# A change to a kernel

A Trainium2 kernel in raw Bass. Each change is traced through the code before it is run; then its result is given, and at the end why.

## The reference

~~~python
import numpy as np
import jax
import jax.numpy as jnp
def _softmax(x, axis=-1):
    return jax.nn.softmax(x, axis=axis)
def _gelu(x):
    return jax.nn.gelu(x, approximate=True)
def _silu(x):
    return jax.nn.silu(x)
def _sigmoid(x):
    return jax.nn.sigmoid(x)
def _layernorm(x, axis=-1, eps=1e-05):
    m = jnp.mean(x, axis=axis, keepdims=True)
    v = jnp.var(x, axis=axis, keepdims=True)
    return (x - m) / jnp.sqrt(v + eps)
def _scatter_add(tgt, idx, src, axis=0):
    return tgt.at[idx].add(src)
def _segment_sum(src, seg, n):
    return jax.ops.segment_sum(src, seg, n)
kernel_name = 'mk_macaron_d1_jaxref_r8_df53ac'
def setup_inputs(seed: int=0):
    np.random.seed(seed)
    _w = jnp.asarray
    def _L0_attn_setup():
        import jax, jax.numpy as jnp
        import numpy as np
        B, T, D, H = (64, 64, 128, 128)
        key = jax.random.key(seed)
        k1, k2, k3 = jax.random.split(key, 3)
        scale = 0.02
        return {'x': jax.random.normal(k1, (B, T, D), dtype=jnp.float32), 'Wi': jax.random.normal(k2, (H, D), dtype=jnp.float32) * scale, 'bi': jnp.zeros((H,), dtype=jnp.float32), 'Wh': jax.random.normal(k3, (H, H), dtype=jnp.float32) * scale, 'bh': jnp.zeros((H,), dtype=jnp.float32)}
    _L0_attn_in = _L0_attn_setup()
    def _L0_ffn_setup():
        import jax, jax.numpy as jnp
        import numpy as np
        B, T, D, E = (4, 128, 128, 8)
        HD = 4 * D
        key = jax.random.key(seed)
        k1, k2, k3, k4 = jax.random.split(key, 4)
        std = 0.5 * D ** (-0.5)
        bound = 3.0 ** 0.5 * std
        x = jax.random.normal(k1, (B, T, D), dtype=jnp.float32)
        router_w = jax.random.normal(k2, (E, D), dtype=jnp.float32) * 0.02
        expert_fc = jax.random.uniform(k3, (E, D, HD), dtype=jnp.float32, minval=-bound, maxval=bound)
        expert_proj = jax.random.normal(k4, (E, D, HD), dtype=jnp.float32) * 0.02
        return {'x': x, 'router_w': router_w, 'expert_fc': expert_fc, 'expert_proj': expert_proj}
    _L0_ffn_in = _L0_ffn_setup()
    _d = {'L0_attn_x': _L0_attn_in['x'], 'L0_attn_Wi': _L0_attn_in['Wi'], 'L0_attn_bi': _L0_attn_in['bi'], 'L0_attn_Wh': _L0_attn_in['Wh'], 'L0_attn_bh': _L0_attn_in['bh'], 'L0_ffn_router_w': _L0_ffn_in['router_w'], 'L0_ffn_expert_fc': _L0_ffn_in['expert_fc'], 'L0_ffn_expert_proj': _L0_ffn_in['expert_proj']}
    _x0 = _d['L0_attn_x']
    _d['L0_attn_x'] = jax.random.normal(jax.random.fold_in(jax.random.key(seed), 1), (16, 512, 128), dtype=_x0.dtype)
    del _x0
    return _d
def reference(L0_attn_x, L0_attn_Wi, L0_attn_bi, L0_attn_Wh, L0_attn_bh, L0_ffn_router_w, L0_ffn_expert_fc, L0_ffn_expert_proj):
    def _L0_attn_ref(x, Wi, bi, Wh, bh):
        import jax, jax.numpy as jnp
        import numpy as np
        B, T, D, H = (64, 64, 128, 128)
        xi = jnp.einsum('btd,hd->bth', x, Wi) + bi
        def step(h, xt):
            h_new = jnp.tanh(xt + h @ Wh.T + bh)
            return (h_new, h_new)
        h0 = jnp.zeros((x.shape[0], Wh.shape[0]), dtype=x.dtype)
        _, hs = jax.lax.scan(step, h0, jnp.swapaxes(xi, 0, 1))
        return jnp.swapaxes(hs, 0, 1)
    def _L0_ffn_ref(x, router_w, expert_fc, expert_proj):
        import jax, jax.numpy as jnp
        import numpy as np
        B, T, D, E = (4, 128, 128, 8)
        HD = 4 * D
        logits = jnp.einsum('btd,ed->bte', x, router_w)
        probs = jax.nn.softmax(logits, axis=-1)
        expert_ids = jnp.argmax(probs, axis=-1)
        mask = jax.nn.one_hot(expert_ids, E, dtype=x.dtype)
        h = jnp.einsum('btd,edh->ebth', x, expert_fc)
        h = jnp.square(jax.nn.relu(h))
        out_e = jnp.einsum('ebth,edh->ebtd', h, expert_proj)
        output = jnp.einsum('ebtd,bte->btd', out_e, mask)
        return output
    x = L0_attn_x
    x = x + 0.5 * _L0_ffn_ref(_layernorm(x, axis=-1), L0_ffn_router_w, L0_ffn_expert_fc, L0_ffn_expert_proj)
    x = x + _L0_attn_ref(_layernorm(x, axis=-1), L0_attn_Wi, L0_attn_bi, L0_attn_Wh, L0_attn_bh)
    x = x + 0.5 * _L0_ffn_ref(_layernorm(x, axis=-1), L0_ffn_router_w, L0_ffn_expert_fc, L0_ffn_expert_proj)
    return x
_drawn_inputs = setup_inputs
def setup_inputs(seed=0):
    import zlib
    import numpy as np
    out = dict(_drawn_inputs(seed))
    spreads = {'L0_attn_bi': (0.0, 0.1), 'L0_attn_bh': (0.0, 0.1)}
    factors = {}
    for name, (base, spread) in spreads.items():
        noise = np.random.default_rng([zlib.crc32(name.encode()), seed]).standard_normal(out[name].shape)
        drawn = base * np.exp(spread * noise) if base else spread * noise
        out[name] = jnp.asarray(drawn.astype(out[name].dtype))
    for name, factor in factors.items():
        out[name] = (out[name] * factor).astype(out[name].dtype)
    return out
~~~

## The kernel

This version passes the check below. Parts that the changes do not touch are left out, as marked.

~~~python
from contextlib import ExitStack
import concourse.bass as bass
from concourse import mybir
F32 = mybir.dt.float32
BF16 = mybir.dt.bfloat16
I32 = mybir.dt.int32
U32 = mybir.dt.uint32
ALU = mybir.AluOpType
ACT = mybir.ActivationFunctionType
AX_X = mybir.AxisListType.X
P = 128
EPS = 1e-5
B, T, D, E, HD = 16, 512, 128, 8, 512
HC = HD // P
TH = P // B
UNIT = 32
UR = UNIT * B // P
NU = T // UNIT
NT = NU * UR
BEAT = 4
FIRST = [2, 2, 3, 3, 4, 1, 1]
MIDDLE = [1, 1, 1, 1, 1, 1, 1, 1, 1, 1, 2, 1, 1, 1, 1]
SECOND = [1, 1, 2, 1, 1, 2, 2, 2, 1, 1, 1, 1]
W = 2 * D + 2
XN, XR, IDX, EXP = 0, D, 2 * D, 2 * D + 1
REACH = NT * P + P
DUMMY = E * REACH // P
TILES2 = NT + E - 1
RING = 12
ZRING = 4
BACK = 3
JMAX = UR * max(FIRST + MIDDLE + SECOND)
SMAX = JMAX + E - 1
ARRIVE = [5.5, 9.5, 9.8, 26, 27, 28, 30, 31, 36, 37, 42, 43, 48, 49, 54, 55]
BULK = [(24, "rows", 6), (24.1, "rows", 7), (31, "rows", 8), (31.1, "rows", 9), (38, "rows", 10),
        (38.1, "rows", 11), (42, "rows", 12), (42.1, "rows", 13), (49, "rows", 14), (49.1, "rows", 15),
        (64, "dummy", 0)]
PR = {"proj": 11.298, "first": 1.608, "second": -16.845, "mid": -13.374, "due": 7.859, "gather": 4.938, "dve": 0.612, "act": 0.108, "pe": 1.786, "tile": 2.11, "chain": 0.734, "land": 1.11, "load": 5.527}
TURNS = ("turn", "turn2", "hadd", "proj")
class Route:
    def __init__(self, index, second, u0, nu):
        self.index, self.second, self.u0, self.nu = index, second, u0, nu
        self.units = range(u0, u0 + nu)
        self.n0, self.J = u0 * UR, nu * UR
        self.S = self.J + E - 1
        self.lo = self.hi = 0
        self.last = second and u0 + nu == NU
class Middle:
    def __init__(self, index, u0, nu):
        self.index, self.u0, self.nu = index, u0, nu
        self.units = range(u0, u0 + nu)
        self.n0, self.J = u0 * UR, nu * UR
class Beat:
    def __init__(self, at):
        self.at, self.tile, self.steps, self.turns, self.pe, self.dve = at, None, [], [], [], []
def lay_out():
    routes, u = [], 0
    for nu in FIRST:
        routes.append(Route(len(routes), False, u, nu))
        u += nu
    u = 0
    for nu in SECOND:
        r = Route(len(routes), True, u, nu)
        r.lo = max(r.n0 - (E - 1), 0)
        r.hi = TILES2 if r.last else r.n0 + r.J
        u += nu
        routes.append(r)
# ... lines 68 to 72 left out
def plan(routes, middles):
    TILE, Z, CHAIN, TANH = PR["tile"], 0.22, PR["chain"], 0.19
    ROW, LAND, LOAD, ROOT = 1.70, PR["land"], PR["load"], 0.7
    STATS, NORM, TURN, HALF = 1.25, 1.1, 0.45, 0.9
# ... lines 77 to 79 left out
    on_act = {"turn": 0.65, "turn2": 0.65, "proj": 0.65}
    first = [r for r in routes if not r.second]
    second = [r for r in routes if r.second]
    def routing(r):
        n = range(r.J // 4)
        out = [("hadd", r, i) for i in n] if r.second else []
        out += [("stats", r, i) for i in n] + [("root", r)]
        for i in n:
            out += [("norm", r, i), ("turn", r, i)]
            if i:
                out.append(("logits", r, i - 1))
        out += [("logits", r, n[-1]), ("pick", r), ("rank", r)]
        return out + ([("place", r), ("list", r, 0), ("list", r, 1)] if r.second else [("slots", r, 0), ("slots", r, 1), ("experts", r)])
    def middle(m):
        out = []
        for i in range(m.nu):
            out += [("add", m.u0 + i), ("mstats", m, i)]
        out.append(("mroot", m))
        for i in range(m.nu):
            out += [("mnorm", m, i), ("turn2", m.u0 + i), ("xi", m.u0 + i), ("bias", m.u0 + i)]
        return out
    beats, pool_order, sp_items, order = [], [], [], []
    pool_wait, pool_free = [], 0.0
    jobs = [[-9.0, [("weights",)]], [0.0, routing(first[0])], [PR["proj"], [("proj", i) for i in range(E)]]]
    jobs += [[1.0 + PR["first"] * r.u0, routing(r)] for r in first[1:]]
    now, dve_at, act_at, t = 0.0, 6.0, 6.0, 0
    scattered, landed, gathered, done = {}, {}, {}, {}
    tiles1 = [(r, k) for r in first for k in range(r.S)]
    at1 = at2 = 0
    stores_left = {r.index: r.S for r in first}
    lg_owner, lg_free = None, 0.0
    given = set()
    last_stage = dict(zip(second[1:], second))
    def pool_until(limit):
        nonlocal pool_free
        while pool_wait:
            start = max(pool_free, min(p[0] for p in pool_wait))
            if start >= limit:
                return
            p = min((p for p in pool_wait if p[0] <= start), key=lambda p: p[1])
            pool_wait.remove(p)
            pool_free = start + p[4]
            pool_order.append(p[2])
            p[3](pool_free)
    def rows_landed(r):
        return lambda at: scattered.setdefault(r.index, []).append(at + LAND)
    def ready(r):
        rows = scattered.get(r.index, [])
        if len(rows) < r.J + int(r.last):
            return None
        known = done.get(("list", r, 1) if r.second else ("experts", r))
        return None if known is None else max(rows + [known])
    def possible(piece, b):
        what, key = piece[0], piece[-1] if len(piece) == 1 else piece[1]
        at = lambda *p: done.get(p)
        if what == "weights":
            return 7.0
        if what in TURNS and ("weights",) not in done:
            return None
        if what == "place" and key.u0:
            return None if ("list", last_stage[key], 1) not in done else at("rank", key)
        if what == "stats":
            if not key.second:
                return ARRIVE[key.u0 + piece[2]]
            return max(at("hadd", key, i) for i in range(key.J // 4))
        if what in ("norm", "mnorm"):
# ... lines 146 to 160 left out
        if what in ("slots", "place"):
# ... lines 162 to 165 left out
        if what == "turn2":
            if key >= ZRING and ("xi", key - ZRING) not in done:
                return None
            m = next(m for m in middles if key in m.units)
# ... lines 170 to 172 left out
        if what == "xi":
            return None if key >= 2 and t - len(b.steps) < UNIT * (key - 1) else at("turn2", key)
        return 0.0
    while at1 < len(tiles1) or at2 < TILES2 or t < T or jobs or pool_wait:
        b = Beat(len(beats))
        choice = None
        if at1 < len(tiles1):
            a = ready(tiles1[at1][0])
            if a is not None and now >= a + LOAD:
                choice = tiles1[at1]
        if choice is None and at2 < TILES2:
            a = ready(next(r for r in second if r.last or at2 < r.hi - (E - 1)))
            if a is not None and now >= a + LOAD + 0.5:
                choice = (None, at2)
        if choice is not None and len(order) >= RING and landed.get(len(order) - RING, 1e9) > now:
            choice = None
        if choice is not None:
# ... lines 190 to 193 left out
            b.tile = len(order)
            order.append((now, choice))
        while t < T and len(b.steps) < BEAT and done.get(("bias", t // UNIT), 1e9) <= now:
            b.steps.append(t)
            t += 1
        tile, n = b.tile is not None, len(b.steps)
        dve_at = max(dve_at, now) + (0 if not tile else 1.27 if n else 0.98)
        act_at = max(act_at, now) + (0 if not tile else 1.64 if n else 1.5) + TANH * n
        pe_at = now + (TILE if tile else 0) + Z * n
        on_tile = now + (0 if not tile else 1.27 if n else 0.98)
        until = max(pe_at, now + CHAIN * n, now + 0.35)
        dve_room, act_room, pe_room = until + PR["dve"], until + PR["act"], pe_at + PR["pe"]
        due = t // UNIT + PR["due"]
        def urgency(job):
            what, key = (job[1][0] + (None,))[:2]
            if what in ("add", "mstats", "mroot", "mnorm", "turn2", "xi", "bias"):
                u = key if isinstance(key, int) else key.u0
                return u - 40 if u <= due else u + PR["mid"]
            return job[0]
        for job in sorted(jobs, key=urgency):
            while job[1]:
                piece = job[1][0]
                what = piece[0]
                at = possible(piece, b)
                if at is None or at > now + (0.6 if what not in on_pe and what != "rank" else 0):
                    break
                if what in TURNS and len(b.turns) == 2:
                    break
                pe = on_pe.get(what, 0.11 * (piece[1].J + 1) if what == "rank" else 0)
                dve, act = on_dve.get(what, 0), on_act.get(what, 0)
                if pe and pe_at + pe > pe_room and (b.pe or b.turns) or dve and dve_at + dve > dve_room and dve_at > on_tile + 0.4 or (
                        act and act_at + act > act_room and act_at > now + 0.4):
                    break
                job[1].pop(0)
# ... lines 228 to 236 left out
                if what in TURNS:
                    b.turns.append(piece)
                elif pe:
                    b.pe.append(piece)
                elif dve:
                    b.dve.append(piece)
                if what in ("root", "mroot"):
                    pool_wait.append((dve_at + 0.1, -10, piece, lambda at, p=piece: done.__setitem__(p, at + 0.2), ROOT + 0.16 * piece[1].J))
                elif what in ("turn", "logits"):
                    lg_owner = piece[1].index
                elif what == "place" or what == "slots" and piece[2]:
                    lg_owner, lg_free = None, dve_at
                    r = piece[1]
                    for j in range(r.J):
                        pool_wait.append((dve_at, (r.u0 if not r.second else 500) + j / 100, ("scatter", r, j), rows_landed(r), ROW))
                elif what == "list" and piece[2] == 0 and piece[1].last:
                    sp_items.append((dve_at - 1.0, ("close",)))
# ... lines 254 to 256 left out
        now = max(until, pe_at, dve_at - 0.5, act_at - 0.4)
        if beats and beats[-1].tile is not None:
            g = beats[-1].tile
            r = order[g][1][0]
            if r is None:
                pool_wait.append((now, 400 + g / 1000, ("put", g), lambda at, g=g: landed.__setitem__(g, at + LAND), ROW))
            else:
                sp_items.append((now, ("store", g)))
                landed[g] = now + LAND + 0.3
                stores_left[r.index] -= 1
                if not stores_left[r.index]:
# ... lines 268 to 271 left out
                    jobs += [[0, middle(m)] for m in middles if m.u0 in r.units]
        pool_until(now)
        for r in second:
            if r not in given and t >= (r.u0 + r.nu) * UNIT:
                given.add(r)
                jobs.append([PR["second"] + r.u0, routing(r)])
        beats.append(b)
        assert len(beats) < 3000
    for g, (at, what) in enumerate(order):
# ... lines 281 to 286 left out
    sp_items += [(at, (what, i)) for at, what, i in BULK]
    sp_items += [(18.0 + 8 * r.index, ("zero", r)) for r in first[1:]]
    sp_order = [w for _, w in sorted(sp_items, key=lambda s: s[0])]
    return beats, [w for _, w in order], pool_order, sp_order, now
def build(nc, x, Wi, bi, Wh, bh, router_w, expert_fc, expert_proj, out):
    routes, middles = lay_out()
    first = [r for r in routes if not r.second]
    second = [r for r in routes if r.second]
    beats, tiles, pool_order, sp_order = plan(routes, middles)[:4]
    NG = len(tiles)
    tile_at = lambda n: beats[n].tile if 0 <= n < len(beats) else None
    is_second = [r is None for r, _ in tiles]
    route_of = {u: r for r in first for u in r.units}
    tiles_of = {r.index: [g for g, (q, _) in enumerate(tiles) if q is r] for r in first}
    add_no = {p[1]: i + 1 for i, p in enumerate(p for b in beats for p in b.dve if p[0] == "add")}
    turn_no = {p: i + 1 for i, p in enumerate(p for b in beats for p in b.turns)}
    turn_no = {p: n + 1 for p, n in turn_no.items()}
    pos_no = {p[1].index: i + 1 for i, p in enumerate(p for b in beats for p in b.dve
                                                     if p[0] == "place" or p[0] == "slots" and p[2])}
    lg_order = [p[1].index for b in beats for p in b.pe if p[0] == "logits" and p[2] == 0]
    logits_no = {p[1:]: i + 1 for i, p in enumerate(p for b in beats for p in b.pe if p[0] == "logits")}
    logits_no = {(r.index, i): n for (r, i), n in logits_no.items()}
# ... lines 309 to 313 left out
    with ExitStack() as ctx:
        def sb(name, shape, dt=F32):
            return ctx.enter_context(nc.sbuf_tensor(name, shape, dt))
        def psum(name, shape=(P, 512)):
            return ctx.enter_context(nc.psum_tensor(name, list(shape), F32))
        def sem(name):
            return ctx.enter_context(nc.semaphore(name))
        rows = {r.index: (r.S + 3) // 4 * 4 * P for r in first}
        xs1_dram = [nc.dram_tensor(f"xs1_dram{r.index}", [rows[r.index], D], F32).ap() for r in first]
        ys1_dram = [nc.dram_tensor(f"ys1_dram{r.index}", [rows[r.index], D], F32).ap() for r in first]
        xs2_dram = nc.dram_tensor("xs2_dram", [(DUMMY + 1) * P, W], F32).ap()
# ... lines 325 to 332 left out
        rw_raw = sb("rw_raw", [E, D])
        wT = sb("wT", [P, 2 * P + E])
        WiT, WhT, rwT = wT[:, 0:P], wT[:, P:2 * P], wT[:, 2 * P:2 * P + E]
        bias2 = sb("bias2", [P, 2])
        bias = sb("bias", [P, 1])
        ident = sb("ident", [P, P])
        before = sb("before", [P, P], BF16)
        ones = sb("ones", [P, P], BF16)
# ... lines 341 to 367 left out
        first_tile = sb("first_tile", [P, E])
        end_tile = sb("end_tile", [P, len(first), E])
        posw = sb("posw", [P, JMAX, E])
        posf = sb("posf", [P, JMAX])
        pos = sb("pos", [P, 2, NT], I32)
        cmp2 = sb("cmp2", [P, SMAX, E])
        exf = sb("exf", [P, SMAX])
        eoff = sb("eoff", [P, len(first), SMAX], I32)
        NS = len(second)
        total = sb("total", [P, NS + 1, E])
# ... lines 378 to 384 left out
        WIN = max(r.hi - r.lo for r in second)
# ... lines 386 to 398 left out
        mT = psum("mT")
        hp = psum("hp", (P, 2, 512))
        xTp, yp, lg = psum("xTp"), psum("yp"), psum("lg")
        s_in = [sem(f"s_in{u}") for u in range(NU)]
        s_w, s_fc, s_pr = sem("s_w"), sem("s_fc"), sem("s_pr")
        s_const, s_blank, s_kc = sem("s_const"), sem("s_blank"), sem("s_kc")
        s_zero = [sem(f"s_zero{r.index}") for r in first]
        s_dummy, s_rest, s_close = sem("s_dummy"), sem("s_rest"), sem("s_close")
        s_dve = sem("s_dve")
# ... lines 408 to 422 left out
        def state(t):
            u, s = divmod(t, UNIT)
            th, j = divmod(s, UR)
            at = B + u * 512 + j * P + th * B
            return hsT[:, at:at + B]
        def z_step(t):
            u, s = divmod(t, UNIT)
            th, j = divmod(s, UR)
            return z[:, u % 2, j * P + th * B:j * P + (th + 1) * B]
        def loaded(engine, g):
            engine.wait_ge(s_load[g % RING], 16 * (g // RING + 1))
        def put_landed(engine, g):
            n = sum(is_second[i] == is_second[g] for i in range(g % RING, g + 1, RING))
            engine.wait_ge((s_put if is_second[g] else s_store)[g % RING], 16 * n)
        def stage_of(n):
            return next(i for i, r in enumerate(second) if r.last or n < r.hi - (E - 1))
        @block.sync
        def _(sp):
            def rows_in(u):
                for j in range(UR):
                    sp.dma_start(pay[:, u * UR + j, XR:XR + D],
                                 x[:, u * UNIT:(u + 1) * UNIT, :].rearrange("b (th j) d -> j th b d", j=UR)[j]
                                 ).then_inc(s_in[u], 16)
            def zero(r):
                n = rows[r.index] // (4 * P)
                sp.dma_start(xs1_dram[r.index].rearrange("(p r c) d -> p r (c d)", p=P, c=4),
                             zeros[:, :].unsqueeze(1).to_broadcast([P, n, 512])).then_inc(s_zero[r.index], 16)
            def load(g):
                r, k = tiles[g]
                if r is None:
                    i = stage_of(k)
                    if k == 0:
                        sp.wait_ge(s_dummy, 16)
                    if k == 0 or stage_of(k - 1) != i:
                        sp.wait_ge(s_list, i + 1)
                        for q in second[:i + 1]:
                            sp.wait_ge(s_scat[q.index], 16 * q.J)
                        if second[i].last:
                            sp.wait_ge(s_close, 16 * E)
                    at = nc.values_load(list_i[0:1, k:k + 1], engines=[mybir.EngineType.SP], min_val=0, max_val=DUMMY * P,
                                        skip_runtime_bounds_check_because="made from counts of tokens")
                elif k == 0:
                    sp.wait_ge(s_scat[r.index], 16 * r.J)
                if g >= RING:
                    if is_second[g - RING]:
                        put_landed(sp, g - RING)
                    else:
                        sp.wait_ge(s_tx, g - RING + 1)
                if r is None:
                    sp.dma_start(xs_sb[:, g % RING, :], xs2_dram[bass.ds(at, P), :]).then_inc(s_load[g % RING], 16)
                else:
                    sp.dma_start(xs_sb[:, g % RING, 0:D], xs1_dram[r.index][k * P:(k + 1) * P, :]).then_inc(s_load[g % RING], 16)
            def store(g):
                r, k = tiles[g]
                sp.wait_ge(s_y, g + 1)
                sp.dma_start(ys1_dram[r.index][k * P:(k + 1) * P, :], y_sb[:, g % RING, :]).then_inc(s_store[g % RING], 16)
            def close(e):
                at = nc.values_load(rest_i[0:1, e:e + 1], engines=[mybir.EngineType.SP], min_val=0, max_val=DUMMY * P - P,
                                    skip_runtime_bounds_check_because="made from counts of tokens")
                sp.dma_start(xs2_dram[bass.ds(at, P), :], blank[:, :]).then_inc(s_close, 16)
            rows_in(0)
            sp.wait_ge(s_const, 1)
            zero(first[0])
            for u in range(1, 3):
                rows_in(u)
            sp.dma_start(proj_raw, expert_proj.rearrange("e d h -> d e h")).then_inc(s_pr, 16)
            sp.dma_start(fc_sb[:, :].rearrange("p (e h) -> p e h", e=E),
                         expert_fc.rearrange("e d h -> d e h")).then_inc(s_fc, 16)
            for u in range(3, 6):
                rows_in(u)
            for what in sp_order:
                if what[0] == "load":
                    load(what[1])
                elif what[0] == "store":
                    store(what[1])
                elif what[0] == "rows":
                    rows_in(what[1])
                elif what[0] == "zero":
                    zero(what[1])
                elif what[0] == "dummy":
                    sp.wait_ge(s_blank, 2)
                    sp.dma_start(xs2_dram[DUMMY * P:(DUMMY + 1) * P, :], blank[:, :]).then_inc(s_dummy, 16)
                elif what[0] == "close":
                    sp.wait_ge(s_rest, 1)
                    for e in range(E):
                        close(e)
            for s in s_zero:
                sp.wait_ge(s, 16)
            sp.wait_ge(s_close, 16 * E)
            for g in range(NG - RING, NG):
                put_landed(sp, g)
        @block.gpsimd
        def _(pool):
            pool.memset(zeros[:, :], 0.0).then_inc(s_const, 1)
            pool.memset(ident[:, :], 0.0).then_inc(s_const, 1)
            pool.memset(before[:, :], 1.0).then_inc(s_const, 1)
            pool.memset(ones[:, :], 1.0).then_inc(s_const, 1)
            pool.memset(hsT[:, 0:B], 0.0).then_inc(s_const, 1)
            pool.iota(part_i[:, :], pattern=[[0, 1]], base=0, channel_multiplier=1).then_inc(s_const, 1)
            pool.iota(time_i[:, :, :], pattern=[[UNIT, NU], [1, UR]], base=0, channel_multiplier=0).then_inc(s_const, 1)
            pool.iota(kio_i[:, :], pattern=[[1, TILES2 + 1]], base=0, channel_multiplier=0).then_inc(s_const, 1)
            pool.wait_ge(s_const, 8)
            pool.affine_select(out=ident[:, :], in_=ident[:, :], compare_op=ALU.not_equal, fill=1.0, base=0,
                               pattern=[[-1, P]], channel_multiplier=1).then_inc(s_const, 1)
            pool.affine_select(out=before[:, :], in_=before[:, :], compare_op=ALU.is_gt, fill=0.0, base=0,
                               pattern=[[1, P]], channel_multiplier=-1).then_inc(s_const, 1)
            pool.memset(half[:, :], -0.5).then_inc(s_pool, 1)
            pool.memset(blank[:, :], 0.0).then_inc(s_blank, 1)
            pool.wait_ge(s_blank, 1)
            pool.memset(blank[:, IDX:IDX + 1], 1.0).then_inc(s_blank, 1)
            pool.memset(list_f[:, :], float(DUMMY)).then_inc(s_const, 1)
            pool.memset(listed[:, 0:1], 0.0).then_inc(s_const, 1)
            pool.wait_ge(s_pool, 1)
            links = [1]
            def root(what, c):
                w = 2 if what == "mroot" else int(c.second)
                v = veps[:, w, c.n0:c.n0 + c.J]
                pool.wait_ge(s_stats, 4 * stats_no["mstats" if what == "mroot" else "stats", c.index, c.J // 4 - 1])
                pool.tensor_scalar(v, mv[:, w, c.n0:c.n0 + c.J, 1], EPS, None, ALU.add).then_inc(s_pool, 1)
                links[0] += 1
                pool.wait_ge(s_pool, links[0])
                pool.tensor_tensor(rstd[:, w, c.n0:c.n0 + c.J], v, half[:, 0:c.J], ALU.pow).then_inc(s_root, 1)
            def scatter(r, j):
                if j == 0:
                    pool.wait_ge(s_pos, pos_no[r.index])
                    if not r.second:
                        pool.wait_ge(s_zero[r.index], 16)
                n = r.n0 + j
                if r.second:
                    pool.indirect_dma_start(
                        out=xs2_dram, in_=pay[:, n, :], in_offset=None,
                        out_offset=bass.IndirectOffsetOnAxis(ap=pos[:, 1, n:n + 1].bitcast(U32), axis=0),
                    ).then_inc(s_scat[r.index], 16)
                else:
                    pool.indirect_dma_start(
                        out=xs1_dram[r.index], in_=pay[:, n, XN:XN + D], in_offset=None,
                        out_offset=bass.IndirectOffsetOnAxis(ap=pos[:, 0, n:n + 1].bitcast(U32), axis=0),
                    ).then_inc(s_scat[r.index], 16)
            def gather(r, u, j):
                if j == 0:
                    for i in range(RING):
                        put_landed(pool, max(g for g in tiles_of[r.index] if g % RING == i)) if any(
                            g % RING == i for g in tiles_of[r.index]) else None
                    if u >= BACK:
                        pool.wait_ge(s_add, add_no[u - BACK])
                n = u * UR + j
                pool.indirect_dma_start(
                    out=back[:, u % BACK, j, :], out_offset=None, in_=ys1_dram[r.index][0:r.S * P, :],
                    in_offset=bass.IndirectOffsetOnAxis(ap=pos[:, 0, n:n + 1].bitcast(U32), axis=0)).then_inc(s_gath[u], 16)
            def put(g):
                pool.wait_ge(s_y, g + 1)
                pool.indirect_dma_start(
                    out=out.rearrange("b t d -> (b t) d"), in_=y_sb[:, g % RING, :], in_offset=None,
                    out_offset=bass.IndirectOffsetOnAxis(ap=xs_sb[:, g % RING, IDX:IDX + 1].bitcast(U32), axis=0),
                    bounds_check=B * T - 1, oob_is_err=False).then_inc(s_put[g % RING], 16)
            for what in pool_order:
                if what[0] in ("root", "mroot"):
                    root(*what)
                elif what[0] == "scatter":
                    scatter(*what[1:])
                elif what[0] == "gather":
                    gather(*what[1:])
                elif what[0] == "put":
                    put(what[1])
        @block.vector
        def _(dve):
            chain, pieces = [0], [0]
            def link(ins):
                chain[0] += 1
                ins.then_inc(s_dve, 1)
                dve.wait_ge(s_dve, chain[0])
            def statistics(what, c, i):
                if what == "mstats":
                    w = 2
                elif c.second:
                    w = 1
                    dve.wait_ge(s_evac, turn_no["hadd", c, i])
# ... lines 600 to 610 left out
            def normalise(what, c, i):
                w = 2 if what == "mnorm" else int(c.second)
                dve.wait_ge(s_root, root_no["mroot" if what == "mnorm" else "root", c.index])
                for n in range(c.n0 + 4 * i, c.n0 + 4 * i + 4):
                    dve.tensor_scalar(pay[:, n, XN:XN + D], pay[:, n, XR:XR + D], mv[:, w, n, 0:1], rstd[:, w, n:n + 1],
                                      ALU.subtract, ALU.mult).then_inc(s_norm, 1)
            def pick(r):
                J = r.J
# ... lines 619 to 624 left out
                dve.tensor_tensor(oh[:, 0:J, :], wgt[:, 0:J, :], best[:, 0:J].unsqueeze(2).to_broadcast([P, J, E]),
                                  ALU.is_equal).then_inc(s_oh, 1)
                if r.second:
                    link(dve.tensor_scalar(pay[:, r.n0:r.n0 + J, EXP:EXP + 1].bitcast(I32), best[:, 0:J].unsqueeze(2),
                                           float(-HD), float(E * HD), ALU.mult, ALU.add))
            def slots(r, part):
                J, S = r.J, r.S
# ... lines 632 to 646 left out
            def experts(r):
                S = r.S
                link(dve.tensor_tensor(cmp2[:, 0:S, :], kio[:, 0:S].unsqueeze(2).to_broadcast([P, S, E]),
                                       end_tile[:, r.index, :].unsqueeze(1).to_broadcast([P, S, E]), ALU.is_ge))
                link(dve.tensor_reduce(exf[:, 0:S], cmp2[:, 0:S, :], AX_X, ALU.add))
                dve.tensor_scalar(eoff[:, r.index, 0:S], exf[:, 0:S], float(E - 1), float(HD), ALU.min, ALU.mult).then_inc(s_eoff, 1)
            def place(r):
                J, s = r.J, second.index(r)
                rk3 = lg[:, 0:(J + 1) * E].rearrange("p (j e) -> p j e", e=E)
                dve.wait_ge(s_rank, rank_no[r.index])
                link(dve.tensor_tensor(posw[:, 0:J, :], rk3[:, 0:J, :], total[:, s, :].unsqueeze(1).to_broadcast([P, J, E]), ALU.add))
                link(dve.tensor_tensor(posw[:, 0:J, :], posw[:, 0:J, :], oh[:, 0:J, :], ALU.mult))
                link(dve.tensor_reduce(posf[:, 0:J], posw[:, 0:J, :], AX_X, ALU.add))
                link(dve.tensor_tensor(total[:, s + 1, :], rk3[:, J, :], total[:, s, :], ALU.add))
                dve.tensor_scalar(pos[:, 1, r.n0:r.n0 + J], posf[:, 0:J], float(DUMMY * P - 1), None, ALU.min).then_inc(s_pos, 1)
            def enter(r, part):
                s, n = second.index(r), r.hi - r.lo
                if part == 0:
                    if r.last:
                        dve.tensor_scalar(rest_i[:, :], total[:, s + 1, :], 0.0, None, ALU.add).then_inc(s_rest, 1)
                    link(dve.tensor_scalar(rounded[:, :], total[:, s + 1, :], float(P - 1 if r.last else 0), None, ALU.add))
                    link(dve.tensor_scalar(full[:, s + 1, :], rounded[:, :], 7, None, ALU.arith_shift_right))
                    link(dve.tensor_tensor(fresh[:, :], full[:, s + 1, :], full[:, s, :], ALU.subtract))
# ... lines 670 to 689 left out
            def copy_xT(g):
                dve.wait_ge(s_tx, g + 1)
                if g >= 2:
                    dve.wait_ge(s_m1, g - 1)
                dve.tensor_copy(xT_sb[:, g % 2, :], xTp[:, 0:P]).then_inc(s_xt, 1)
            def relu(g):
                dve.wait_ge(s_m1, g + 1)
                if g >= 2:
                    dve.wait_ge(s_sq, 2 * (g - 1))
                dve.tensor_scalar(r_sb[:, g % 2, :], hp[:, g % 2, :], 0.0, None, ALU.max).then_inc(s_relu, 1)
            def finish(g):
                dve.wait_ge(s_m2, g + 1)
                if g >= RING:
                    put_landed(dve, g - RING)
                if is_second[g]:
                    dve.scalar_tensor_tensor(out=y_sb[:, g % RING, :], in0=yp[:, 0:D], scalar=0.5, in1=xs_sb[:, g % RING, XR:XR + D],
                                             op0=ALU.mult, op1=ALU.add).then_inc(s_y, 1)
                else:
                    dve.tensor_scalar(y_sb[:, g % RING, :], yp[:, 0:D], 0.5, None, ALU.mult).then_inc(s_y, 1)
            def add_back(u):
                dve.wait_ge(s_gath[u], 16 * UR)
                v = pay[:, u * UR:(u + 1) * UR, XR:XR + D]
                dve.tensor_tensor(v, v, back[:, u % BACK, :, :], ALU.add).then_inc(s_add, 1)
                dve.wait_ge(s_add, add_no[u])
            def add_bias(u):
                dve.wait_ge(s_xi, u + 1)
                if u == 0:
                    dve.wait_ge(s_kc, 8)
                v = z[:, u % 2, :]
                dve.tensor_scalar(v, v, bias[:, 0:1], None, ALU.add).then_inc(s_bias, 1)
            def add_states(r, i):
                dve.wait_ge(s_tr, turn_no["hadd", r, i])
                v = pay[:, r.n0 + 4 * i:r.n0 + 4 * i + 4, XR:XR + D]
                dve.tensor_tensor(v, v, mT[:, :].rearrange("p (j d) -> p j d", d=D), ALU.add).then_inc(s_evac, 1)
# ... lines 724 to 739 left out
            def side(piece):
                what = piece[0]
                if what in ("stats", "mstats"):
                    statistics(*piece)
                elif what in ("norm", "mnorm"):
                    normalise(*piece)
                elif what == "pick":
                    pick(piece[1])
                elif what == "slots":
                    slots(*piece[1:])
                elif what == "experts":
                    experts(piece[1])
                elif what == "place":
                    place(piece[1])
                elif what == "list":
                    enter(*piece[1:])
                elif what == "add":
                    add_back(piece[1])
                elif what == "bias":
                    add_bias(piece[1])
                elif what == "weights":
                    dve.wait_ge(s_tr, 1)
                    dve.tensor_copy(wT[:, :], mT[:, 0:2 * P + E]).then_inc(s_evac, 1)
                    dve.tensor_tensor(bias[:, :], bias2[:, 0:1], bias2[:, 1:2], ALU.add).then_inc(s_kc, 1)
            for b in beats:
                now, after, last = b.tile, tile_at(b.at + 1), tile_at(b.at - 1)
                states = [p for p in b.turns if p[0] == "hadd"]
                if after is not None and b.steps:
                    copy_xT(after)
                if now is not None:
                    relu(now)
                for p in states:
                    add_states(*p[1:])
                if last is not None:
                    finish(last)
                for p in b.dve:
                    side(p)
        @block.scalar
        def _(act):
# ... lines 779 to 786 left out
            def tanh(t):
                act.wait_ge(s_mm, t + 1)
                act.activation(state(t), z_step(t), ACT.Tanh).then_inc(s_h, 1)
            def load_offset(g):
                r, k = tiles[g]
                if r is None:
                    loaded(act, g)
                    table = xs_sb[0:1, g % RING, EXP:EXP + 1].bitcast(I32)
                else:
                    act.wait_ge(s_eoff, r.index + 1)
                    table = eoff[0:1, r.index, k:k + 1]
                offsets[g] = nc.values_load(table, engines=[mybir.EngineType.Activation], min_val=0, max_val=(E - 1) * HD,
                                            skip_runtime_bounds_check_because="made from the number of an expert")
            def stage(g, half, n):
                w = HD // 2
                if half == 0:
                    if g == 0:
                        act.wait_ge(s_fc, 16)
                    if g >= 2:
                        act.wait_ge(s_m1, g - 1)
                act.activation(w_sb[:, g % 2, half * w:(half + n) * w], fc_sb[:, bass.ds(offsets[g] + half * w, n * w)],
                               ACT.Copy).then_inc(s_wst, n)
            def square(g, half, n):
                w = HC // 2
                if half == 0:
                    act.wait_ge(s_relu, g + 1)
                    if g >= 2:
                        act.wait_ge(s_m2, g - 1)
                act.activation(s_sb[:, g % 2, half * w:(half + n) * w, :].rearrange("p c t -> p (c t)"),
                               r_sb[:, g % 2, half * w * P:(half + n) * w * P], ACT.Square).then_inc(s_sq, n)
            def copy_x(g):
                act.wait_ge(s_tx, g + 1)
                if g >= 2:
                    act.wait_ge(s_m1, g - 1)
                act.activation(xT_sb[:, g % 2, :], xTp[:, 0:P], ACT.Copy).then_inc(s_xt, 1)
            def evacuate(what, *key):
                n = turn_no[(what, *key)]
                act.wait_ge(s_tr, n)
                if what == "turn":
# ... lines 826 to 828 left out
                    dst = xrt[:, m % 2, :]
                elif what == "turn2":
                    if key[0] >= ZRING:
                        act.wait_ge(s_xi, key[0] - ZRING + 1)
# ... lines 833 to 836 left out
            for b in beats:
                after, last = tile_at(b.at + 1), tile_at(b.at - 1)
                turns = [p if p[0] != "hadd" else None for p in b.turns] + [None, None]
                if b.steps:
                    for i in range(BEAT):
                        if i < len(b.steps):
                            tanh(b.steps[i])
                        if last is not None and i < 2:
                            square(last, i, 1)
                        if i == 1:
                            if turns[0]:
                                evacuate(*turns[0])
                            if after is not None:
                                load_offset(after)
                        if after is not None and i >= 2:
                            stage(after, i - 2, 1)
                    if turns[1]:
                        evacuate(*turns[1])
                else:
                    if last is not None:
                        square(last, 0, 2)
                    if after is not None:
                        copy_x(after)
# ... lines 860 to 867 left out
        def _(pe):
            offsets = {}
            def transpose4(n, ins):
                if n > 1:
                    pe.wait_ge(s_evac, n - 1)
                at = 0
                for a in ins:
                    k = a.shape[0]
                    last = pe.transpose(mT[:, at:at + k], a, ident[0:k, 0:k])
                    at += k
                last.then_inc(s_tr, 1)
            def turn(piece):
                what, key = piece[0], piece[1]
                n = turn_no[piece]
                if what == "turn":
                    pe.wait_ge(s_norm, 4 * norm_no["norm", key.index, piece[2]])
                    at = key.n0 + 4 * piece[2]
                    transpose4(n, [pay[:, at + q, XN:XN + D] for q in range(4)])
                elif what == "turn2":
                    m = next(m for m in middles if key in m.units)
                    pe.wait_ge(s_norm, 4 * norm_no["mnorm", m.index, key - m.u0])
                    transpose4(n, [pay[:, UR * key + q, XN:XN + D] for q in range(4)])
                elif what == "hadd":
                    u = key.u0 + piece[2]
                    pe.wait_ge(s_h, (u + 1) * UNIT)
                    transpose4(n, [hsT[:, B + u * 512 + q * P:B + u * 512 + (q + 1) * P] for q in range(4)])
                else:
                    pe.wait_ge(s_pr, 16)
                    transpose4(n, [proj_raw[:, key, h * P:(h + 1) * P] for h in range(HC)])
            def logits(r, i, half):
                m = logits_no[r.index, i]
                if half == 0:
                    if i == 0 and lg_order.index(r.index):
                        pe.wait_ge(s_pos, pos_no[lg_order[lg_order.index(r.index) - 1]])
                    pe.wait_ge(s_evac, turn_no["turn", r, i])
                for q in (2 * half, 2 * half + 1):
                    j = 4 * i + q
                    mm = pe.matmul(lg[:, j * E:(j + 1) * E], xrt[:, m % 2, q * P:(q + 1) * P], rwT, start=True, stop=True)
                if half:
                    mm.then_inc(s_logits, 1)
            def rank(r):
                pe.wait_ge(s_oh, pick_no[r.index])
                n = r.J * E
                ohc = oh[:, 0:r.J, :].rearrange("p j e -> p (j e)")
                pe.matmul(lg[:, 0:n], before[:, :], ohc, start=True, stop=False, skip_group_check=True)
                for s in range(1, r.J + 1):
                    mm = pe.matmul(lg[:, s * E:n + E], ones[:, :], ohc[:, 0:n + E - s * E], start=False,
                                   stop=(s == r.J), skip_group_check=True)
                mm.then_inc(s_rank, 1)
            def inputs(u, half):
                if half == 0:
                    pe.wait_ge(s_evac, turn_no["turn2", u])
                    if u >= 2:
                        pe.wait_ge(s_h, UNIT * (u - 1))
                for q in (2 * half, 2 * half + 1):
                    mm = pe.matmul(z[:, u % 2, q * P:(q + 1) * P], WiT, xnT[:, u % ZRING, q * P:(q + 1) * P],
                                   start=(q == 0), stop=False, skip_group_check=True)
                if half:
                    mm.then_inc(s_xi, 1)
            def load_offset(g):
                r, k = tiles[g]
                if r is None:
                    table = xs_sb[0:1, g % RING, EXP:EXP + 1].bitcast(I32)
                else:
                    pe.wait_ge(s_eoff, r.index + 1)
                    table = eoff[0:1, r.index, k:k + 1]
                offsets[g] = nc.values_load(table, engines=[mybir.EngineType.PE], min_val=0, max_val=(E - 1) * HD,
                                            skip_runtime_bounds_check_because="made from the number of an expert")
            def turn_x(g):
                loaded(pe, g)
                if g:
                    pe.wait_ge(s_xt, g)
                pe.transpose(xTp[:, 0:P], xs_sb[:, g % RING, XN:XN + D], ident[:, :]).then_inc(s_tx, 1)
            def product1(g, half):
                if half == 0:
                    pe.wait_ge(s_xt, g + 1)
                    if g >= 2:
                        pe.wait_ge(s_relu, g - 1)
                pe.wait_ge(s_wst, 2 * g + 1 + half)
                for h in range(half * HC // 2, (half + 1) * HC // 2):
                    mm = pe.matmul(hp[:, g % 2, h * P:(h + 1) * P], w_sb[:, g % 2, h * P:(h + 1) * P], xT_sb[:, g % 2, :],
                                   start=True, stop=True)
                if half:
                    mm.then_inc(s_m1, 1)
            def product2(g, half):
                pe.wait_ge(s_sq, 2 * g + 1 + half)
                if half == 0:
                    if g == 0:
                        pe.wait_ge(s_evac, max(turn_no["proj", i] for i in range(E)))
                    else:
                        pe.wait_ge(s_y, g)
                for h in range(half * HC // 2, (half + 1) * HC // 2):
                    mm = pe.matmul(yp[:, 0:D], s_sb[:, g % 2, h, :], projT[:, bass.ds(offsets[g] + h * D, D)],
                                   start=(h == 0), stop=(h == HC - 1))
                if half:
                    mm.then_inc(s_m2, 1)
            def step(t):
                if t % UNIT == 0:
                    pe.wait_ge(s_bias, t // UNIT + 1)
                if t:
                    pe.wait_ge(s_h, t)
                pe.matmul(z_step(t), WhT, state(t - 1) if t else hsT[:, 0:B], start=False, stop=True,
                          skip_group_check=True).then_inc(s_mm, 1)
            def split(piece, half):
                if piece[0] == "logits":
                    logits(piece[1], piece[2], half)
                else:
                    inputs(piece[1], half)
            pe.wait_ge(s_const, 10)
            pe.wait_ge(s_w, 80)
            transpose4(1, [w_raw[:, 0, :], w_raw[:, 1, :], rw_raw[:, :]])
            for b in beats:
                now, after, last = b.tile, tile_at(b.at + 1), tile_at(b.at - 1)
                n = len(b.steps)
                products = [p for p in b.pe if p[0] != "rank"]
                if n > 0:
                    step(b.steps[0])
                if after is not None:
                    turn_x(after)
                if now is not None:
                    product1(now, 0)
                if b.turns:
                    turn(b.turns[0])
                if n > 1:
                    step(b.steps[1])
                if now is not None:
                    product1(now, 1)
                for p in products:
                    split(p, 0)
                if n > 2:
                    step(b.steps[2])
                if last is not None:
                    product2(last, 0)
                if len(b.turns) > 1:
                    turn(b.turns[1])
                if n > 3:
                    step(b.steps[3])
                if last is not None:
                    product2(last, 1)
                for p in products:
                    split(p, 1)
                if after is not None:
                    load_offset(after)
                for p in b.pe:
                    if p[0] == "rank":
                        rank(p[1])
_INS = ['L0_attn_x', 'L0_attn_Wi', 'L0_attn_bi', 'L0_attn_Wh', 'L0_attn_bh', 'L0_ffn_router_w', 'L0_ffn_expert_fc',
        'L0_ffn_expert_proj']
_OUTS = [((16, 512, 128), 'float32')]
def kernel(**inputs):
    import numpy as _np
    import concourse.bacc as _bacc
    from concourse import mybir as _mybir
    from concourse.bass_utils import run_bass_kernel_spmd as _run
    nc = _bacc.Bacc("TRN2", target_bir_lowering=False, num_devices=1)
    arrays, args = {}, []
    for name in _INS:
        a = _np.ascontiguousarray(inputs[name])
        arrays[f"in_{name}_dram"] = a
        args.append(nc.dram_tensor(f"in_{name}_dram", a.shape, _mybir.dt.from_np(a.dtype), kind="ExternalInput").ap())
    for i, (shape, dtype) in enumerate(_OUTS):
        dt = _mybir.dt.from_np(_np.dtype(dtype))
        args.append(nc.dram_tensor(f"out_{i}_dram", shape, dt, kind="ExternalOutput").ap())
    build(nc, *args)
    r = _run(nc, [arrays], core_ids=[0])
    return r.results[0]["out_0_dram"]
~~~

## The check

Each version is built for the chip and then run in the instruction-level simulator with its race detector on. The run must end, and the outputs must be finite and agree with the reference within bounds. A version can fail by a data race, a semaphore race, a deadlock, NaN or inf, wrong values, a read of memory that it has not written, or a refusal by the build. The simulator fills memory that was never written with NaN and refuses most reads of bytes that still belong to an earlier tile.

## Change 1, to the kernel above

~~~diff
--- before.py
+++ after.py
@@ -482,7 +482,6 @@
                 sp.dma_start(xs2_dram[bass.ds(at, P), :], blank[:, :]).then_inc(s_close, 16)
             rows_in(0)
             sp.wait_ge(s_const, 1)
-            zero(first[0])
             for u in range(1, 3):
                 rows_in(u)
             sp.dma_start(proj_raw, expert_proj.rearrange("e d h -> d e h")).then_inc(s_pr, 16)
@@ -498,7 +497,7 @@
                 elif what[0] == "rows":
                     rows_in(what[1])
                 elif what[0] == "zero":
-                    zero(what[1])
+                    pass
                 elif what[0] == "dummy":
                     sp.wait_ge(s_blank, 2)
                     sp.dma_start(xs2_dram[DUMMY * P:(DUMMY + 1) * P, :], blank[:, :]).then_inc(s_dummy, 16)
@@ -506,8 +505,6 @@
                     sp.wait_ge(s_rest, 1)
                     for e in range(E):
                         close(e)
-            for s in s_zero:
-                sp.wait_ge(s, 16)
             sp.wait_ge(s_close, 16 * E)
             for g in range(NG - RING, NG):
                 put_landed(sp, g)
@@ -545,8 +542,6 @@
             def scatter(r, j):
                 if j == 0:
                     pool.wait_ge(s_pos, pos_no[r.index])
-                    if not r.second:
-                        pool.wait_ge(s_zero[r.index], 16)
                 n = r.n0 + j
                 if r.second:
                     pool.indirect_dma_start(
~~~

### Trace

1. The hunks in order.
 - Sync prologue: `zero(first[0])` goes. It wrote `xs1_dram[0]` from `zeros` and incremented `s_zero[0]` by 16.
 - `sp_order` loop: the "zero" items become `pass`, so `xs1_dram[1..6]` are no longer filled and `s_zero[1..6]` get no increment.
 - Sync tail: the final waits on all of `s_zero` go.
 - Pool `scatter`: the wait `pool.wait_ge(s_zero[r.index], 16)` goes for first-pass routes.

2. Could a wait on `s_zero` remain and hang? The printed waits on it were the tail loop and the one in `scatter`, and both are removed together with all increments. The left-out ranges could hold another, but no printed line suggests it. At the start, `sp.wait_ge(s_const, 1)` stays and is met by the Pool memset of `zeros`. No deadlock arises from these lines.

3. Does the removal leave an unordered pair? The old pair was fill against scatter on `xs1_dram[r]`. With the fill gone, only scatters write it. In `load(g)`, at `k == 0`, the queue waits `sp.wait_ge(s_scat[r.index], 16 * r.J)`. Route 0 has nu = 2, UR = 32*16/128 = 4, so J = 8 and the wait is for 128. Eight scatters each add 16, so the full count means all have landed. Loads for k = 1, 2, ... are issued by the same queue after that wait. Scatter-to-load ordering is therefore intact.

4. Who writes the rows that the loads read? `rows` for route 0 is (15+3)//4*4*128 = 16*128 = 2048, with S = J + E - 1 = 15. The loads for k = 0..14 read `xs1_dram[r.index][k * P:(k + 1) * P, :]`, 15*128 = 1920 rows. The eight scatters each write at most 128 rows, one per partition of `pos[:, 0, n:n + 1]`, hence at most 1024 distinct rows. At least 896 of the 1920 rows loaded have no writer. This count does not depend on the routing or on the left-out body of `slots`.

5. The same count at a middle route and at the last. Route 4 has nu = 4, J = 16, S = 23: 2944 rows loaded, at most 2048 written. Route 6 has nu = 1, J = 4, S = 11: 1408 loaded, at most 512 written. The gap is always 7 tiles, 896 rows. `tiles1` lists every k in `range(r.S)`, and the planning loop runs until `at1` reaches its length, so all those loads are issued.

6. Does something else fill the gaps? `blank` goes only into `xs2_dram`, by "dummy" and `close`. `xs1_dram[r]` is a separate tensor per route, written in the printed lines only by `zero` and `scatter`. No fill remains, so the gap rows hold the never-written pattern, NaN.

7. Where does the NaN go? If the load is let through, the DMA copies it into `xs_sb[:, g % RING, 0:D]`. `turn_x` then runs `pe.transpose(xTp[:, 0:P], xs_sb[...], ident)`. The Trainium skill describes the transpose as a MATMUL in transpose mode with identity as operand; it does not say how a NaN travels through it. If values move singly, column p of `xTp` is NaN for each padding token; if sums are formed, NaN reaches more columns. Either way `xTp`, then `xT_sb`, would hold NaN.

8. Could the NaN be harmless in the end? With single moves, `product1` puts NaN only in the padding token's column of `hp`, since the contraction is over d. Whatever `product2` makes of it stays in that token's row of `yp`; `finish` writes that row to `y_sb`, and `store` copies it to `ys1_dram`. `gather` indexes with the same `pos[:, 0, ...]` as the scatter, so real tokens fetch real rows. The output might thus stay finite, but the check also counts NaN on the way.

9. The other changed places: `zeros` loses these readers and costs nothing; the removed tail waits covered only the removed DMAs. The wait on `s_pos` before scatter remains, so the indices are ready.

10. Weighing: no race, no cycle and no illegal operand follows. The certain fault is that every first-pass route loads at least 896 rows nobody wrote. It is met at the loads of route 0's tiles, on every schedule. Since unwritten memory reads as NaN, the forecast is NaN found on the way; a report worded as a read of unwritten memory is the near alternative. A pass would require the simulator to tolerate NaN in rows that no token gathers.

Verdict before the run: it produces NaN or inf (chance of passing: 7 in 100).

### Result

The version produced NaN or inf.

~~~text
NonfiniteError: xs1_dram0 has 2688 nan elements, 16.40625%
~~~

## Why change 1 failed

Another version passed the same check. Against the failing version (the hunks that bear on the fault; 5 others are left out):

~~~diff
--- before.py
+++ after.py
@@ -482,6 +483,7 @@
                 sp.dma_start(xs2_dram[bass.ds(at, P), :], blank[:, :]).then_inc(s_close, 16)
             rows_in(0)
             sp.wait_ge(s_const, 1)
+            zero(first[0])
             for u in range(1, 3):
                 rows_in(u)
             sp.dma_start(proj_raw, expert_proj.rearrange("e d h -> d e h")).then_inc(s_pr, 16)
@@ -497,7 +499,7 @@
                 elif what[0] == "rows":
                     rows_in(what[1])
                 elif what[0] == "zero":
-                    pass
+                    zero(what[1])
                 elif what[0] == "dummy":
                     sp.wait_ge(s_blank, 2)
                     sp.dma_start(xs2_dram[DUMMY * P:(DUMMY + 1) * P, :], blank[:, :]).then_inc(s_dummy, 16)
@@ -542,6 +546,8 @@
             def scatter(r, j):
                 if j == 0:
                     pool.wait_ge(s_pos, pos_no[r.index])
+                    if not r.second:
+                        pool.wait_ge(s_zero[r.index], 16)
                 n = r.n0 + j
                 if r.second:
                     pool.indirect_dma_start(
~~~

Route 0's `xs1_dram[0]` is written only by `zero` and by the scatters. Change 1 drops `zero(first[0])`, so only token rows are filled. The scatters write at most 8·128 = 1024 rows, while `load` reads `xs1_dram[r.index][k * P:(k + 1) * P, :]` for k = 0 to 14, that is 1920 rows. The other rows keep the simulator's NaN fill.

The message fits one such load. 2688 / 0.1640625 = 16384 = 128·128 elements, one tile, and 2688 / 128 = 21 whole rows. That tile likely holds 107 token rows and 21 padding rows. Which k it was is not printed. The complaint names the DRAM source, so it likely stops at the DMA's read, before the transpose.

The repair restores `zero(first[0])` and `zero(what[1])`, and `pool.wait_ge(s_zero[r.index], 16)` lets each fill land before the scatters write over it. This cures the unwritten read. The deciding rule, that unwritten memory is NaN and NaN counts as failure, comes from the stated check and the message.

On a chip the padding rows would hold leftover bytes. The gather uses the scatter's `pos`, so it fetches only token rows, and finite leftovers stay out of the result. The Trainium skill's TensorE page gives the transpose as a MATMUL against identity; whether leftover NaN or inf would spread to other rows is left open here, so harm is unclear.

The trace in hindsight. The forecast was right. Step 4 decided it: at most 1024 written rows against 1920 loaded, recounted and correct; steps 5 and 6 extend it to other routes and exclude another printed writer. The result settles step 10's doubt about tolerance: the simulator does not accept NaN in rows that no token gathers. It also shows that step 7's question about the transpose was not needed, since the message names `xs1_dram0` itself. How NaN crosses the transpose stays open. The count in step 4 needed no left-out body. Step 6 rests on printed writers only, and step 2's absence of further `s_zero` waits was not checkable in the left-out ranges.

To carry over. When a change removes the fill of a padded buffer, compare the most rows the scatters can write with the rows the loads read, even if no later gather uses the padding.
